# A change to a kernel

A Trainium2 kernel in raw Bass. Each change is traced through the code before it is run; then its result is given, and at the end why.

## The inputs

From the reference program:

~~~python
kernel_name = 'mk_seq_postln_d1_jaxref_r8_74b03e'
~~~

The reference program's inputs, by name, type and shape:

~~~text
L0_attn_x: float32 [8, 1024, 128]
L0_attn_Wq: float32 [128, 128]
L0_attn_bq: float32 [128]
L0_attn_Wk1: float32 [128, 128]
L0_attn_bk1: float32 [128]
L0_attn_Wk2: float32 [128, 128]
L0_attn_bk2: float32 [128]
L0_attn_Wv1: float32 [128, 128]
L0_attn_bv1: float32 [128]
L0_attn_Wv2: float32 [128, 128]
L0_attn_bv2: float32 [128]
L0_attn_g1: float32 [16]
L0_attn_g2: float32 [16]
L0_attn_g3: float32 [16]
L0_attn_g4: float32 [16]
L0_attn_ln_g: float32 [128]
L0_attn_ln_b: float32 [128]
L0_attn_Wo: float32 [128, 128]
L0_attn_bo: float32 [128]
L0_ffn_router_w: float32 [8, 128]
L0_ffn_router_b: float32 [8]
L0_ffn_w1: float32 [8, 128, 512]
L0_ffn_b1: float32 [8, 512]
L0_ffn_w2: float32 [8, 512, 128]
L0_ffn_b2: float32 [8, 128]
L0_ffn_gamma: float32 [128]
L0_ffn_beta: float32 [128]
~~~

## The kernel

This version passes the check below. Parts that the changes do not touch are left out, as marked.

~~~python
from contextlib import ExitStack
import concourse.bass as bass
from concourse import mybir
BATCHES, SEQ, C, HEADS, FF = 8, 1024, 128, 16, 512
HEAD = C // HEADS
EPS = 1e-5
TILE = 128
SEQ_TILES = SEQ // TILE
TILES = 4
GROUP = TILES * TILE
SEQ_GROUPS = SEQ // GROUP
# ... lines 12 to 18 stand in the diff
    f32r = mybir.dt.float32r
    ALU = mybir.AluOpType
    ACT = mybir.ActivationFunctionType
    x_v = x.rearrange("b (p t) c -> b p t c", t=SEQ_TILES)
    out_v = out.rearrange("b (p t) c -> b p t c", t=SEQ_TILES)
    ctx = ExitStack()
    with ctx:
        def sb(name, shape, dt=f32):
            return ctx.enter_context(nc.sbuf_tensor(name, shape, dt))
        def bank(name):
            return ctx.enter_context(nc.psum_tensor(name, [128, 512], f32))
        def sem(name):
            return ctx.enter_context(nc.semaphore(name))
        ident = sb("ident", [128, 128])
        ones = sb("ones", [128, 128])
        center = sb("center", [128, 2, 128])
        spread64 = sb("spread64", [128, 128], f32r)
        head_mask = sb("head_mask", [128, 128])
        w_raw = sb("w_raw", [128, 6, 128])
        AqT = sb("AqT", [128, XW])
        A_kv = sb("A_kv", [128, 5, 128])
        WoT = sb("WoT", [128, 128])
        Wog = sb("Wog", [128, 128])
# ... lines 42 to 50 stand in the diff
        u_rows = sb("u_rows", [128, 128])
# ... lines 52 to 57 left out
        beta_rows = sb("beta_rows", [128, C])
# ... lines 59 to 66 stand in the diff
        gv = sb("gv", [128, 2, 128])
# ... lines 68 to 79 left out
        xu = [sb(f"xu{i}", [128, TILES, C]) for i in range(2)]
# ... lines 81 to 102 left out
        res = [sb(f"res{i}", [128, TILES, C]) for i in range(2)]
        turn_ps = bank("turn_ps")
        z_ps = [bank("z_ps0"), bank("z_ps1")]
        up_ps = [bank("up_ps0"), bank("up_ps1"), bank("up_ps2")]
# ... lines 107 to 114 stand in the diff
        vec_turned = sem("vec_turned")
        cols_ready = sem("cols_ready")
# ... lines 117 to 123 stand in the diff
        kv_turned = sem("kv_turned")
# ... lines 125 to 136 stand in the diff
        s_done = sem("s_done")
        pt_done = sem("pt_done")
        p_done = sem("p_done")
        xT_done = sem("xT_done")
# ... lines 141 to 144 left out
        G_out = sem("G_out")
# ... lines 146 to 155 left out
        EV_out = sem("EV_out")
        S_out = sem("S_out")
# ... lines 158 to 160 left out
        PQlo_out = sem("PQlo_out")
# ... lines 162 to 186 left out
        xu_out = sem("xu_out")
# ... lines 188 to 193 left out
        def wait(eng, s, value):
            if isinstance(value, int) and value <= 0:
                return
            eng.wait_ge(s, value)
# ... lines 198 to 201 left out
        def y1_tile(t):
            return z_ps[t // 2][:, t % 2 * 256 + C:t % 2 * 256 + 256]
        def y1_pairs(i):
            return z_ps[i][:, :].rearrange("p (t c) -> p c t", c=2 * C)[:, C:2 * C, :]
        def y2_tile(t):
            return down_ps[:, t * C:(t + 1) * C]
        def y2_pairs(i):
# ... lines 209 to 222 stand in the diff
            eng.tensor_tensor(y2g[:, two_tiles, :], y2n[:, two_tiles, :], rows(gamma_rows[:, :], 2), ALU.mult).then_inc(end_y2g[h], 1)
# ... lines 224 to 235 stand in the diff
            eng.tensor_tensor(S12g[:, :, :], rows(S12[:, :], 2), gmask[:, 2:4, :], ALU.mult).then_inc(m_step, 1)
            wait(eng, m_step, k + 4)
            eng.tensor_tensor(M_half[:, :], T_sb[:, 0, :], T_sb[:, 1, :], ALU.add).then_inc(M_out, 1)
# ... lines 239 to 311 stand in the diff
                sp.wait_ge(end_res, h + 1)
                sp.dma_start(out_v[BATCHES - 1, :, t:t + 2, :], res[1][:, 2 * h:2 * h + 2, :]).then_inc(res_free[1], 16)
            sp.wait_ge(res_free[0], 16 * (BATCHES + 1))
            sp.wait_ge(res_free[1], 16 * (BATCHES + 2))
        @block.gpsimd
# ... lines 317 to 352 stand in the diff
                pool.tensor_tensor(mr4[:, :].rearrange("p (i t) -> p i t", t=2), two(st4, 1),
                                   rstd4[:, :].rearrange("p (i t) -> p i t", t=2), ALU.mult).then_inc(mr4_out, 1)
                wait(pool, mr4_out, m + 1)
# ... lines 356 to 362 stand in the diff
                if st.prev and not st.last:
                    wait(pool, y2n_out, n)
                    pool.tensor_tensor(y2g[:, :, :], y2n[:, :, :], rows(gamma_rows[:, :]), ALU.mult).then_inc(y2g_out, 1)
                    wait(pool, y2g_out, n)
                    wait(pool, x1beta_out, n)
                    wait(pool, res_out, n - 2)
                    pool.tensor_tensor(y3[(s - 1) % 2][:, :, :], y2g[:, :, :], x1beta[(s - 1) % 2][:, :, :], ALU.add).then_inc(y3_out, 1)
                if st.prev2 and not st.prep:
# ... lines 371 to 399 stand in the diff
            act.dma_start(bo_rows[:, :], spread(bo)).then_inc(bo_loaded, 16)
# ... lines 401 to 406 stand in the diff
                act.activation(lnb_wide[:, :], ones[:, :], ACT.Copy, scale=cols[:, 3:4]).then_inc(lnb_ready, 1)
                act.wait_ge(o_turned, 1)
# ... lines 409 to 415 stand in the diff
                wait(act, r1_out, m)
                for t in range(TILES):
                    if t % 2 == 0:
                        wait(act, z_done, m * 2 + (t // 2 + 1))
                    act.activation(z_sq[:, t, :], z_ps[t // 2][:, t % 2 * 256:t % 2 * 256 + C], ACT.Square,
                                   accum_out=z_sum[:, t:t + 1]).then_inc(sq_out, 1)
                wait(act, sq_out, m * TILES + TILES)
                std(z_sum[:, :], std1, std1_out, 1.0 / C)
            def PT_copy(b):
                wait(act, pt_done, b + 1)
                wait(act, p_done, b)
                act.activation(PT_sb[:, :], prep_ps[:, 0:XW], ACT.Copy).then_inc(PT_out, 1)
            def PQ_upper(b):
                wait(act, p_done, b + 1)
                wait(act, z_done, b * (SEQ_GROUPS * 2))
                act.activation(PQ_hi[:, :], prep_ps[:, :], ACT.Copy).then_inc(PQhi_out, 1)
            def result(m, buf, q):
                wait(act, nb4_out, m + 1)
                wait(act, res_free[buf], 16 * (q + 1))
                for t in range(TILES):
                    last = act.activation(res[buf][:, t, :], y3[buf][:, t, :], ACT.Identity,
                                          scale=rstd4[:, t:t + 1], bias=nb4[:, t:t + 1])
                last.then_inc(res_out, 1)
            def xT_upper(m):
                wait(act, xT_done, m + 1)
                wait(act, z_done, m * 2)
                wait(act, xTlo_out, m)
# ... lines 443 to 469 stand in the diff
                    relu(st, 2)
                    relu(st, 3)
# ... lines 472 to 491 stand in the diff
                    m = n + 1
                    wait(act, x1T_done, m + 1)
# ... lines 494 to 504 stand in the diff
                               bias=eps_col[:, :], scale=1.0 / C).then_inc(done, 1)
            half_std(st3, std3, 0, end_st3, end_std3)
            act.wait_ge(st4_out, GROUPS - 1)
            std(two(st4, 2), std4, std4_out, 1.0 / C)
            half_std(st3, std3, 1, end_st3, end_std3)
            result(GROUPS - 2, GROUPS % 2, BATCHES - 1)
            half_std(st4, std4, 0, end_st4, end_std4)
# ... lines 512 to 540 stand in the diff
                last.then_inc(done, 1)
            def normalize(dst, of_tile, st, rstd, done):
                for t in range(TILES):
                    last = dve.tensor_scalar(dst[:, t, :], of_tile(t), st[:, t // 2, 3 * (t % 2) + 1:3 * (t % 2) + 2],
                                             rstd[:, t:t + 1], ALU.subtract, ALU.mult)
                last.then_inc(done, 1)
            def split_w1():
                dve.wait_ge(ffn_rows, FFN_ROWS)
                dve.tensor_copy(w1_hi[:, :], w1_sb[:, :]).then_inc(w1_split, 1)
                dve.wait_ge(w1_split, 1)
                dve.tensor_tensor(w1_lo[:, :], w1_sb[:, :], w1_hi[:, :].bitcast(f32), ALU.subtract).then_inc(w1_split, 1)
            def xT_rest(m):
                wait(dve, xThi_out, m + 1)
                dve.tensor_tensor(xT_lo[:, :], turn_ps[:, :], xT_hi[:, :].bitcast(f32), ALU.subtract).then_inc(xTlo_out, 1)
            def PQ_rest(b):
                wait(dve, PQhi_out, b + 1)
                dve.tensor_tensor(PQ_lo[:, :], prep_ps[:, 0:256], PQ_hi[:, 0:256].bitcast(f32), ALU.subtract)
                dve.tensor_tensor(PQ_hi[64:128, 256:512], prep_ps[64:128, 256:512],
                                  PQ_hi[64:128, 256:512].bitcast(f32), ALU.subtract).then_inc(PQlo_out, 1)
# ... lines 560 to 567 left out
            def result_bias_here(m):
                dve.wait_ge(r4_out, m + 1)
                dve.scalar_tensor_tensor(out=nb4[:, :].rearrange("p (i t) -> p i t", t=2), in0=two(st4, 1), scalar=-1.0,
                                         in1=rstd4[:, :].rearrange("p (i t) -> p i t", t=2),
                                         op0=ALU.mult, op1=ALU.mult).then_inc(nb4_out, 1)
            def add_y2(n, s):
                wait(dve, down_done, n + 1)
# ... lines 575 to 589 stand in the diff
                    wait(dve, std3_out, n)
                    dve.reciprocal(rstd3[:, :], std3[:, :]).then_inc(r3_out, 1)
                    wait(dve, r3_out, n)
                    wait(dve, y2g_out, n - 1)
# ... lines 594 to 622 stand in the diff
                    dve.reciprocal(rstd1[:, :], std1[:, :]).then_inc(r1_out, 1)
                    wait(dve, r1_out, m + 1)
                    wait(dve, xu_out, m + 1)
                    for t in range(TILES):
                        last = dve.scalar_tensor_tensor(out=y1_tile(t), in0=y1_tile(t),
# ... lines 628 to 640 stand in the diff
                    wait(dve, std2_out, m + 1)
# ... lines 642 to 646 left out
                if st.last:
                    wait(dve, y2n_out, n)
                    dve.tensor_tensor(y2g[:, :, :], y2n[:, :, :], rows(gamma_rows[:, :]), ALU.mult).then_inc(y2g_out, 1)
# ... lines 650 to 657 stand in the diff
                    wait(dve, y2_out, n + 1)
                    stats(y2_pairs, st3, st3_out)
                if st.nxt:
                    m = n + 1
# ... lines 662 to 675 stand in the diff
                dve.wait_ge(down_done, GROUPS + h)
                dve.wait_ge(x1b2_out, GROUPS)
                own_ps = last_ps[h].rearrange("p (t c) -> p t c", c=C)
                dve.tensor_tensor(own_ps, own_ps,
                                  x1b2[own][:, half[h], :], ALU.add).then_inc(end_y2, 1)
# ... lines 681 to 716 left out
        def _(pe):
            def mm(o, lhsT, rhs, start=True, stop=True):
                return pe.matmul(o, lhsT, rhs, start=start, stop=stop)
            def keep_warm(times):
                for _ in range(times):
                    mm(down_ps[:, 0:128], ident[:, :], ident[:, :])
            def turn_kv():
                pe.wait_ge(kv_loaded, 16 * 4)
                for i in range(4):
                    last = pe.transpose(kv_ps[:, i, :], w_raw[:, i, :], ident[:, :])
                last.then_inc(kv_turned, 1)
            def turn_o():
                pe.wait_ge(qo_loaded, 16 * 2)
# ... lines 730 to 758 stand in the diff
                part = slice(k * 128, (k + 1) * 128)
                mm(up_ps[k % len(up_ps)][:, :], w1_hi[:, part], x1T_hi[:, :], start=True, stop=False)
                mm(up_ps[k % len(up_ps)][:, :], w1_lo[:, part], x1T_hi[:, :], start=False, stop=False)
                wait(pe, x1lo_out, n + 1)
# ... lines 763 to 777 stand in the diff
                mm(prep_ps[:, 0:256], PT_sb[:, 0:C], both)
                mm(prep_ps[:, 256:512], PT_sb[:, C:C + 1].to_broadcast([128, 128]), both).then_inc(p_done, 1)
            def ak_e(b):
                wait(pe, EV_out, b + 1)
                for j in range(2):
                    last = mm(prep_ps[:, j * 128:(j + 1) * 128], A_kv[:, 3 + j, :], E_sb[:, j, :])
                last.then_inc(s_done, 1)
            def turn_x1(m, more):
                wait(pe, x1_out, m + 1)
                wait(pe, xTlo_out, m + 2 if more else m + 1)
                for t in range(TILES):
                    last = pe.transpose(turn_ps[:, t * TILE:(t + 1) * TILE], x1[:, t, :], ident[:, :])
                last.then_inc(x1T_done, 1)
            def product(m, b, middle=None):
                wait(pe, PQlo_out, b + 1)
                wait(pe, x1_out, m)
                wait(pe, xTlo_out, m + 1)
                for t in range(TILES):
                    o = z_ps[t // 2][:, t % 2 * 256:t % 2 * 256 + 256]
                    part = slice(t * TILE, (t + 1) * TILE)
                    mm(o, spread64[:, :], PQ_hi[:, 256:512], start=True, stop=False)
                    mm(o, xT_hi[:, part], PQ_hi[:, 0:256], start=False, stop=False)
                    mm(o, xT_hi[:, part], PQ_lo[:, :], start=False, stop=False)
                    last = mm(o, xT_lo[:, part], PQ_hi[:, 0:256], start=False, stop=True)
                    if t % 2 == 1:
# ... lines 803 to 847 stand in the diff
                        to = last_ps[t // 2][:, t % 2 * C:(t % 2 + 1) * C] if st.last else down_ps[:, t * C:(t + 1) * C]
                        if t == 3 and st.nxt and not st.nxt2:
                            turn_x1(n + 1, False)
                        if t == 2 and st.prep:
                            attention_matrix(st.prepared())
                        for k in range(FCH):
                            if t == 2 and k == 2 and st.prep:
                                centered(st.prepared())
                            if t == 0:
                                wait(pe, relu_out, n * FCH + (k + 1))
                            last = mm(to, hT[:, k, t * TILE:(t + 1) * TILE], w2_sb[:, k, :],
                                      start=(k == 0), stop=(k == FCH - 1))
# ... lines 860 to 875 stand in the diff
# ... lines 876 to 891 left out
~~~

## The check

Each version is built for the chip and then run in the instruction-level simulator with its race detector on. The run must end, and the outputs must be finite and agree with the reference within bounds. A version can fail by a data race, a semaphore race, a deadlock, NaN or inf, wrong values, a read of memory that it has not written, or a refusal by the build. The simulator fills memory that was never written with NaN and refuses most reads of bytes that still belong to an earlier tile.

## Change 1, to the kernel above

~~~diff
--- before.py
+++ after.py
@@ -12,7 +12,7 @@
 GROUPS = BATCHES * SEQ_GROUPS
 FCH = FF // 128
 XW = C + 2
-PERIOD = 4
+EARLY = 5
 def build(nc, x, Wq, bq, Wk1, bk1, Wk2, bk2, Wv1, bv1, Wv2, bv2, g1, g2, g3, g4, ln_g, ln_b, Wo, bo,
           w1, b1, w2, b2, gamma, beta, out):
     f32 = mybir.dt.float32
@@ -42,9 +42,10 @@
         bv_rows = sb("bv_rows", [128, 2, 128])
         nbv_rows = sb("nbv_rows", [128, 2, 128])
         vec_rows = sb("vec_rows", [9, 128])
-        g_cols = sb("g_cols", [HEADS, 4])
-        head_sel = sb("head_sel", [HEADS, 128])
-        cols = sb("cols", [128, 13])
+        g_row = sb("g_row", [1, 4, HEADS])
+        scale_row = sb("scale_row", [1, 128])
+        cols = sb("cols", [128, 9])
+        g_rows = sb("g_rows", [128, 4, HEADS])
         gmask = sb("gmask", [128, 4, 128])
         lnb_wide = sb("lnb_wide", [128, 128])
         bo_rows = sb("bo_rows", [128, 128])
@@ -59,8 +60,8 @@
         eps_col = sb("eps_col", [128, 1])
         warm = sb("warm", [128, 1])
         minus = sb("minus", [128, TILES])
-        X = [sb(f"X{i}", [128, SEQ_TILES, XW]) for i in range(2)]
-        G_sb = sb("G_sb", [128, XW])
+        X = sb("X", [128, BATCHES, SEQ_TILES, XW])
+        G_sb = sb("G_sb", [128, BATCHES, XW])
         E_sb = sb("E_sb", [128, 2, 128])
         V_sb = sb("V_sb", [128, 2, 128])
         S_sb = sb("S_sb", [128, 2, 128])
@@ -107,8 +108,10 @@
         down_ps = bank("down_ps")
         prep_ps = bank("prep_ps")
         last_ps = [down_ps[:, 0:2 * C], prep_ps[:, 0:2 * C]]
-        early_ps = up_ps[2]
-        kv_ps = turn_ps[:, :].rearrange("p (j c) -> p j c", c=128)
+        vec_ps = z_ps[0][:, 0:73]
+        u_ps = z_ps[0][:, 128:256]
+        zw_ps = z_ps[1][:, 0:128]
+        kv_ps = z_ps[1][:, :].rearrange("p (j c) -> p j c", c=128)
         kv_loaded = sem("kv_loaded")
         bv_loaded = sem("bv_loaded")
         vec_loaded = sem("vec_loaded")
@@ -117,7 +120,7 @@
         bo_loaded = sem("bo_loaded")
         qo_loaded = sem("qo_loaded")
         ffn_rows = sem("ffn_rows")
-        x_loaded = [sem("x_loaded0"), sem("x_loaded1")]
+        x_loaded = [sem(f"x_loaded{b}") for b in range(BATCHES)]
         res_free = [sem("res_free0"), sem("res_free1")]
         const_set = sem("const_set")
         consts = sem("consts")
@@ -125,12 +128,14 @@
         o_turned = sem("o_turned")
         lnb_ready = sem("lnb_ready")
         WoT_ready = sem("WoT_ready")
+        center_ready = sem("center_ready")
         A_ready = sem("A_ready")
-        nbv_ready = sem("nbv_ready")
         u_done = sem("u_done")
         zw_done = sem("zw_done")
         zw_ready = sem("zw_ready")
+        nbv_ready = sem("nbv_ready")
         masks_ready = sem("masks_ready")
+        AqT_ready = sem("AqT_ready")
         u_ready = sem("u_ready")
         gram_done = sem("gram_done")
         ev_done = sem("ev_done")
@@ -209,14 +214,18 @@
             return down_ps[:, 2 * i * C:(2 * i + 2) * C].rearrange("p (t c) -> p c t", c=C)
         def y2_last(h, t):
             return last_ps[h][:, t * C:(t + 1) * C]
-        def column(v):
-            return v.rearrange("(p o) -> p o", o=1)
+        def row(v):
+            return v.rearrange("(o c) -> o c", o=1)
         def spread(v):
             return v.rearrange("(o c) -> o c", o=1).to_broadcast([128, C])
         def gram_bank(b):
-            return early_ps if isinstance(b, int) and b == 1 else prep_ps
+            return {1: up_ps[2], 2: up_ps[0], 3: up_ps[1], 4: up_ps[0]}.get(b, prep_ps)
+        def ev_bank(b):
+            return up_ps[2] if b == 1 else prep_ps
         def rows(t, n=TILES):
             return t.unsqueeze(1).to_broadcast([128, n, 128])
+        def head_cols():
+            return head_mask[:, :].rearrange("p (h j) -> p h j", j=HEAD).unsqueeze(1).to_broadcast([128, 4, HEADS, HEAD])
         def half_y3(eng, h):
             two_tiles, own = slice(2 * h, 2 * h + 2), (GROUPS - 1) % 2
             eng.wait_ge(end_y2n, h + 1)
@@ -224,12 +233,24 @@
             eng.wait_ge(end_y2g[h], 1)
             eng.wait_ge(x1beta_out, GROUPS)
             eng.tensor_tensor(y3[own][:, two_tiles, :], y2g[:, two_tiles, :], x1beta[own][:, two_tiles, :], ALU.add).then_inc(end_y3[h], 1)
+        def s_out(dve, b):
+            wait(dve, EV_out, b + 1)
+            wait(dve, s_done, b + 1)
+            for j in range(2):
+                last = dve.scalar_tensor_tensor(out=S_sb[:, j, :], in0=V_sb[:, 1 - j, :],
+                                                scalar=cols[:, j:j + 1],
+                                                in1=prep_ps[:, j * 128:(j + 1) * 128],
+                                                op0=ALU.mult, op1=ALU.add)
+            last.then_inc(S_out, 1)
         def prepare(eng, b):
-            wait(eng, EV_out, b + 1)
+            eng.wait_ge(EV_out, b + 1)
             wait(eng, pt_done, b)
+            eng.wait_ge(masks_ready, 1)
             k = b * 4
             eng.tensor_tensor(gv[:, :, :], V_sb[:, :, :], gmask[:, 0:2, :], ALU.mult).then_inc(m_step, 1)
-            wait(eng, S_out, b + 1)
+            if b == 0:
+                s_out(eng, 0)
+            eng.wait_ge(S_out, b + 1)
             eng.tensor_tensor(S12[:, :], S_sb[:, 0, :], S_sb[:, 1, :], ALU.mult).then_inc(m_step, 1)
             wait(eng, m_step, k + 2)
             eng.tensor_tensor(T_sb[:, :, :], S_sb[:, :, :], gv[:, :, :], ALU.mult).then_inc(m_step, 1)
@@ -239,73 +260,47 @@
             wait(eng, M_out, b * 2 + 1)
             eng.tensor_tensor(M_sb[:, :], M_half[:, :], S12g[:, 0, :], ALU.add).then_inc(M_out, 1)
         class Step:
-            def __init__(self, c, i=None):
-                self.c, self.i = c, i
-                self.s = c % PERIOD
-                self.n = c if i is None else i * PERIOD + c
+            def __init__(self, n):
+                self.n, self.s = n, n % 2
                 def has(k):
-                    return i is not None or 0 <= c + k < GROUPS
+                    return 0 <= n + k < GROUPS
                 self.cur, self.prev, self.prev2 = has(0), has(-1), has(-2)
-                self.last = i is None and c == GROUPS - 1
+                self.last = n == GROUPS - 1
                 self.nxt, self.nxt2 = has(1), has(2)
-                self.prep = c == -1 or (c != 0 and c % 2 == 0 and has(2))
-                self.gram = c != -1 and c % 2 == 1 and has(3)
+                self.prep = n == -1 or (n != 0 and n % 2 == 0 and has(2))
+                self.ready = 1 if n == 0 else self.prepared() if self.prep and n != -1 else None
+                self.gram = n % 2 == 1 and has(3) and self.seq(3) >= EARLY
             def prepared(self):
-                return 1 if self.c == -1 else self.seq(2)
+                return self.n + 2 if self.n < 0 else self.seq(2)
             def seq(self, k):
-                q = (self.c + k) // SEQ_GROUPS
-                return q if self.i is None else self.i * (PERIOD // SEQ_GROUPS) + q
-            def slot(self, k):
-                return ((self.s + k) // SEQ_GROUPS) % 2
-            def loads(self, k):
-                q = (self.c + k) // PERIOD + 1
-                return 16 * q if self.i is None else (self.i + q) * 16
-        def run_steps(eng, body):
-            first, loops = 2, (GROUPS - 5) // PERIOD
-            for c in range(-2, first):
-                body(Step(c))
-            with eng.Fori(0, loops) as i:
-                for c in range(first, first + PERIOD):
-                    body(Step(c, i))
-            for c in range(first + loops * PERIOD, GROUPS):
-                body(Step(c))
+                return (self.n + k) // SEQ_GROUPS
+        def run_steps(body):
+            for n in range(-2, GROUPS):
+                body(Step(n))
         VECTORS = 16 * (4 + 6)
         FFN_ROWS = 16 * 5
         block = ctx.enter_context(nc.Block())
         @block.sync
         def _(sp):
-            def load_x(b, slot):
-                sp.dma_start(X[slot][:, :, 0:C], x_v[b, :, :, :]).then_inc(x_loaded[slot], 16)
+            def load_x(b):
+                sp.dma_start(X[:, b, :, 0:C], x_v[b, :, :, :]).then_inc(x_loaded[b], 16)
             for g in range(SEQ_GROUPS):
                 sp.sem_inc(res_free[g], 16)
-            load_x(0, 0)
-            load_x(1, 1)
+            load_x(0)
+            for i, w in enumerate((Wk1, Wk2)):
+                sp.dma_start(w_raw[:, 2 + i, :], w[:, :]).then_inc(kv_loaded, 16)
+            for i, v in enumerate((bk1, bk2, ln_g, ln_b, bq)):
+                sp.dma_start(vec_rows[i:i + 1, :], row(v)).then_inc(vec_loaded, 16)
             for i, g in enumerate((g1, g3, g4, g2)):
-                sp.dma_start(g_cols[:, i:i + 1], column(g)).then_inc(vec_loaded, 16)
-            for i, v in enumerate((bk1, bk2, ln_g, ln_b, bq)):
-                sp.dma_start(vec_rows[i:i + 1, :], v.rearrange("(o c) -> o c", o=1)).then_inc(vec_loaded, 16)
+                sp.dma_start(g_row[:, i, :], row(g)).then_inc(vec_loaded, 16)
             sp.dma_start(vec_rows[5:9, :], b1[0, :].rearrange("(k c) -> k c", c=128)).then_inc(vec_loaded, 16)
+            for b in range(1, BATCHES):
+                load_x(b)
             def store(b):
-                for g in range(1 if isinstance(b, int) and b == BATCHES - 1 else SEQ_GROUPS):
+                for g in range(1 if b == BATCHES - 1 else SEQ_GROUPS):
                     wait(sp, res_out, b * SEQ_GROUPS + (g + 1))
-                    o = (out_v[b, :, :, :] if isinstance(b, int) else
-                         out_v[bass.ds(b, 1), :, :, :].rearrange("o p t c -> (o p) t c"))
-                    sp.dma_start(o[:, g * TILES:(g + 1) * TILES, :], res[g][:, :, :]).then_inc(res_free[g], 16)
-            def reload(b, slot):
-                wait(sp, xu_out, b * SEQ_GROUPS + SEQ_GROUPS)
-                wait(sp, xT_done, b * SEQ_GROUPS + SEQ_GROUPS)
-                sp.dma_start(X[slot][:, :, 0:C],
-                             x_v[b + 2, :, :, :] if isinstance(b, int) else
-                             x_v[bass.ds(b + 2, 1), :, :, :].rearrange("o p t c -> (o p) t c")
-                             ).then_inc(x_loaded[slot], 16)
-            reload(0, 0)
-            reload(1, 1)
-            store(0)
-            with sp.Fori(0, (BATCHES - 4) // 2) as i:
-                for k in range(2):
-                    reload(i * 2 + (k + 2), k)
-                    store(i * 2 + (k + 1))
-            for b in range(BATCHES - 3, BATCHES):
+                    sp.dma_start(out_v[b, :, g * TILES:(g + 1) * TILES, :], res[g][:, :, :]).then_inc(res_free[g], 16)
+            for b in range(BATCHES):
                 store(b)
             for h in range(2):
                 t = TILES + 2 * h
@@ -317,36 +312,35 @@
         def _(pool):
             pool.memset(ident[:, :], 0.0).then_inc(const_set, 1)
             pool.memset(head_mask[:, :], 1.0).then_inc(const_set, 1)
-            pool.memset(head_sel[:, :], 1.0 / (SEQ * SEQ)).then_inc(const_set, 1)
             pool.wait_ge(const_set, 1)
             pool.affine_select(out=ident[:, :], in_=ident[:, :], compare_op=ALU.not_equal, fill=1.0, base=0,
                                pattern=[[-1, 128]], channel_multiplier=1).then_inc(consts, 1)
-            for i in range(2):
-                pool.memset(X[i][:, :, C:C + 1], 1.0)
-                pool.memset(X[i][:, :, C + 1:XW], 0.0)
+            pool.memset(X[:, :, :, C:C + 1], 1.0)
+            pool.memset(X[:, :, :, C + 1:XW], 0.0)
             pool.memset(ones[:, :], 1.0)
             pool.memset(center[:, 0, :], -1.0 / C)
             pool.memset(eps_col[:, :], EPS)
             pool.memset(minus[:, :], -1.0)
+            pool.memset(scale_row[:, :], 1.0 / (SEQ * SEQ))
             pool.memset(AqT[:, C + 1:XW], 0.0).then_inc(consts, 1)
-            pool.wait_ge(const_set, 3)
+            pool.wait_ge(const_set, 2)
             blocks = head_mask[:, :].rearrange("p (h j) -> p h j", j=HEAD)
             pool.affine_select(out=blocks, in_=blocks, compare_op=ALU.is_ge, fill=0.0, base=0,
                                pattern=[[-HEAD, HEADS], [0, HEAD]], channel_multiplier=1).then_inc(const_set, 1)
-            pool.affine_select(out=head_sel[:, :], in_=head_sel[:, :], compare_op=ALU.is_ge, fill=0.0, base=0,
-                               pattern=[[1, 128]], channel_multiplier=-HEAD).then_inc(const_set, 1)
-            pool.wait_ge(const_set, 5)
+            pool.wait_ge(const_set, 3)
             pool.affine_select(out=blocks, in_=blocks, compare_op=ALU.is_ge, fill=0.0, base=HEAD - 1,
-                               pattern=[[HEAD, HEADS], [0, HEAD]], channel_multiplier=-1)
-            pool.affine_select(out=head_sel[:, :], in_=head_sel[:, :], compare_op=ALU.is_ge, fill=0.0, base=HEAD - 1,
-                               pattern=[[-1, 128]], channel_multiplier=HEAD).then_inc(consts, 1)
+                               pattern=[[HEAD, HEADS], [0, HEAD]], channel_multiplier=-1).then_inc(const_set, 1)
             for i, w in enumerate((Wo, Wq)):
                 pool.dma_start(w_raw[:, 4 + i, :], w[:, :]).then_inc(qo_loaded, 16)
             for dst, v in ((b2_rows, b2[0, :]), (beta_rows, beta), (gamma_rows, gamma)):
                 pool.dma_start(dst[:, :], spread(v)).then_inc(ffn_rows, 16)
             pool.dma_start(w1_sb[:, :], w1[0, :, :]).then_inc(ffn_rows, 16)
             pool.dma_start(w2_sb[:, :, :], w2[0, :, :].rearrange("(k p) c -> p k c", p=128)).then_inc(ffn_rows, 16)
-            pool.wait_ge(masks_ready, 1)
+            pool.wait_ge(const_set, 4)
+            pool.wait_ge(cols_ready, 1)
+            pool.tensor_tensor(gmask[:, :, :].rearrange("p i (h j) -> p i h j", j=HEAD),
+                               g_rows[:, :, :].unsqueeze(3).to_broadcast([128, 4, HEADS, HEAD]),
+                               head_cols(), ALU.mult).then_inc(masks_ready, 1)
             def result_bias(m):
                 wait(pool, r4_out, m + 1)
                 wait(pool, res_out, m)
@@ -356,7 +350,7 @@
                 pool.tensor_tensor(nb4[:, :], mr4[:, :], minus[:, :], ALU.mult).then_inc(nb4_out, 1)
             def body(st):
                 n, s = st.n, st.s
-                if st.prep and st.c >= 0:
+                if st.prep and st.n >= 0:
                     prepare(pool, st.prepared())
                     if st.prev2:
                         result_bias(n - 2)
@@ -371,29 +365,29 @@
                     result_bias(n - 2)
                 if st.nxt2:
                     m = n + 2
-                    slot, g = st.slot(2), s % 2
-                    wait(pool, x_loaded[slot], st.loads(2))
-                    if st.c == -2:
+                    b, g = st.seq(2), s
+                    pool.wait_ge(x_loaded[b], 16)
+                    if st.n == -2:
                         pool.wait_ge(u_ready, 1)
                     wait(pool, y1_out, m - 1)
-                    pool.tensor_tensor(xu[s % 2][:, :, :], X[slot][:, g * TILES:(g + 1) * TILES, 0:C],
+                    pool.tensor_tensor(xu[s % 2][:, :, :], X[:, b, g * TILES:(g + 1) * TILES, 0:C],
                                        rows(u_rows[:, :]), ALU.add).then_inc(xu_out, 1)
-                if st.c == -1:
+                if st.n == -1:
                     prepare(pool, 1)
                 if st.nxt:
                     m = n + 1
                     wait(pool, x1_out, m + 1)
-                    if st.c == -1:
+                    if st.n == -1:
                         pool.wait_ge(ffn_rows, FFN_ROWS)
                     wait(pool, y2_out, m - 1)
                     pool.tensor_tensor(x1b2[(s + 1) % 2][:, :, :], x1[:, :, :], rows(b2_rows[:, :]), ALU.add).then_inc(x1b2_out, 1)
                     wait(pool, y3_out, m - 1)
                     pool.tensor_tensor(x1beta[(s + 1) % 2][:, :, :], x1[:, :, :], rows(beta_rows[:, :]), ALU.add).then_inc(x1beta_out, 1)
-            run_steps(pool, body)
+            run_steps(body)
             half_y3(pool, 0)
         @block.scalar
         def _(act):
-            for i, w in enumerate((Wv1, Wv2, Wk1, Wk2)):
+            for i, w in enumerate((Wv1, Wv2)):
                 act.dma_start(w_raw[:, i, :], w[:, :]).then_inc(kv_loaded, 16)
             for i, v in enumerate((bv1, bv2)):
                 act.dma_start(bv_rows[:, i, :], spread(v)).then_inc(bv_loaded, 16)
@@ -401,6 +395,10 @@
             act.wait_ge(consts, 2)
             act.activation(warm[:, :], eps_col[:, :], ACT.Sqrt)
             act.activation(spread64[:, :], ones[:, :], ACT.Copy, scale=1.0 / 64)
+            def less_bv():
+                act.wait_ge(bv_loaded, 16 * 2)
+                act.activation(nbv_rows[:, 0, :], bv_rows[:, 1, :], ACT.Copy, scale=float(SEQ))
+                act.activation(nbv_rows[:, 1, :], bv_rows[:, 0, :], ACT.Copy, scale=float(SEQ)).then_inc(nbv_ready, 1)
             def output_weights():
                 act.wait_ge(consts, 2)
                 act.wait_ge(cols_ready, 1)
@@ -409,7 +407,7 @@
                 act.activation(WoT[:, :], down_ps[:, 0:128], ACT.Copy).then_inc(WoT_ready, 1)
                 act.activation(Wog[:, :], down_ps[:, 0:128], ACT.Copy, scale=cols[:, 2:3]).then_inc(WoT_ready, 1)
                 act.wait_ge(zw_done, 1)
-                act.activation(center[:, 1, :], up_ps[1][:, 0:C], ACT.Copy).then_inc(zw_ready, 1)
+                act.activation(center[:, 1, :], zw_ps, ACT.Copy).then_inc(zw_ready, 1)
             def std(src, dst, done, scale):
                 act.activation(dst[:, :], src, ACT.Sqrt, bias=eps_col[:, :], scale=scale).then_inc(done, 1)
             def squares(m):
@@ -443,27 +441,26 @@
                 act.activation(xT_hi[:, :], turn_ps[:, :], ACT.Copy).then_inc(xThi_out, 1)
             def gram_out(b):
                 wait(act, gram_done, b + 1)
-                wait(act, ev_done, b)
-                wait(act, EV_out, b)
-                act.activation(G_sb[:, :], gram_bank(b)[:, 0:XW], ACT.Copy).then_inc(G_out, 1)
+                act.activation(G_sb[:, b, :], gram_bank(b)[:, 0:XW], ACT.Copy).then_inc(G_out, 1)
             def relu(st, k):
                 n = st.n
                 wait(act, up_done, n * FCH + (k + 1))
                 act.activation(hT[:, k, :], up_ps[k % len(up_ps)][:, :], ACT.Relu, bias=cols[:, 5 + k:6 + k]).then_inc(relu_out, 1)
             def body(st):
                 n, s = st.n, st.s
-                if st.c == -2:
+                if st.n == -2:
                     gram_out(0)
+                    less_bv()
                     xT_upper(0)
                     output_weights()
                     gram_out(1)
                 if st.prev:
                     wait(act, st3_out, n)
                     std(two(st3, 2), std3, std3_out, 1.0 / C)
-                if st.nxt and st.c != 0:
+                if st.nxt:
                     squares(n + 1)
                 if st.cur:
-                    if st.c == 0:
+                    if st.n == 0:
                         act.wait_ge(ffn_rows, FFN_ROWS)
                     relu(st, 0)
                     relu(st, 1)
@@ -472,20 +469,20 @@
                 if st.prev2:
                     wait(act, st4_out, n - 1)
                     std(two(st4, 2), std4, std4_out, 1.0 / C)
-                if st.c == -1:
+                if st.n == -1:
                     xT_upper(1)
+                    gram_out(2)
+                    gram_out(3)
                 if st.nxt:
                     wait(act, st2_out, n + 2)
                     wait(act, r2_out, n + 1)
                     std(two(st2, 2), std2, std2_out, 1.0 / C)
-                if st.nxt2 and st.c >= 0:
+                if st.nxt2 and st.n >= 0:
                     xT_upper(n + 2)
                 if st.prep:
                     PT_copy(st.prepared())
-                if st.c == -1:
-                    squares(1)
-                elif st.prep:
-                    PQ_upper(st.prepared())
+                if st.ready is not None:
+                    PQ_upper(st.ready)
                 if st.prev2:
                     result(n - 2, s % 2, st.seq(-2))
                 if st.nxt:
@@ -494,11 +491,11 @@
                     wait(act, up_done, m * FCH)
                     wait(act, x1lo_out, m)
                     act.activation(x1T_hi[:, :], turn_ps[:, :], ACT.Copy).then_inc(x1hi_out, 1)
-                if st.c == -1:
-                    PQ_upper(1)
+                if st.n == -1:
+                    gram_out(4)
                 if st.gram:
                     gram_out(st.seq(3))
-            run_steps(act, body)
+            run_steps(body)
             def half_std(stats, dst, h, ready, done):
                 act.wait_ge(ready, h + 1)
                 act.activation(dst[:, 2 * h:2 * h + 2], stats[:, h, 2:6:3], ACT.Sqrt,
@@ -512,29 +509,24 @@
             half_std(st4, std4, 1, end_st4, end_std4)
         @block.vector
         def _(dve):
-            dve.wait_ge(consts, 1)
+            dve.wait_ge(consts, 2)
+            dve.tensor_tensor(center[:, 0, :], center[:, 0, :], ident[:, :], ALU.add).then_inc(center_ready, 1)
             dve.wait_ge(kv_turned, 1)
             dve.tensor_tensor(A_kv[:, 0:2, :], kv_ps[:, 0:2, :], rows(ident[:, :], 2), ALU.add)
             dve.tensor_tensor(A_kv[:, 2, :], kv_ps[:, 0, :], ident[:, :], ALU.add)
             dve.tensor_tensor(A_kv[:, 3:5, :], kv_ps[:, 2:4, :], rows(ident[:, :], 2), ALU.add).then_inc(A_ready, 1)
-            dve.wait_ge(consts, 3)
-            dve.tensor_tensor(center[:, 0, :], center[:, 0, :], ident[:, :], ALU.add)
-            dve.wait_ge(bv_loaded, 16 * 2)
-            dve.tensor_scalar(nbv_rows[:, 0, :], bv_rows[:, 1, :], float(SEQ), None, ALU.mult)
-            dve.tensor_scalar(nbv_rows[:, 1, :], bv_rows[:, 0, :], float(SEQ), None, ALU.mult).then_inc(nbv_ready, 1)
+            dve.wait_ge(vec_turned, 1)
+            dve.tensor_copy(g_rows[:, :, :].rearrange("p i h -> p (i h)"), vec_ps[:, 9:73])
+            dve.tensor_copy(cols[:, :], vec_ps[:, 0:9]).then_inc(cols_ready, 1)
             def factors():
-                dve.wait_ge(vec_turned, 1)
-                dve.tensor_copy(cols[:, :], up_ps[0][:, 0:13]).then_inc(cols_ready, 1)
                 dve.wait_ge(cols_ready, 1)
-                for i in range(4):
-                    dve.tensor_scalar(gmask[:, i, :], head_mask[:, :], cols[:, 9 + i:10 + i], None, ALU.mult)
                 dve.tensor_copy(AqT[:, C:C + 1], cols[:, 4:5])
                 dve.wait_ge(qo_loaded, 16 * 2)
-                dve.tensor_tensor(AqT[:, 0:C], w_raw[:, 5, :], ident[:, :], ALU.add).then_inc(masks_ready, 1)
+                dve.tensor_tensor(AqT[:, 0:C], w_raw[:, 5, :], ident[:, :], ALU.add).then_inc(AqT_ready, 1)
             def u_row():
                 dve.wait_ge(u_done, 1)
                 dve.wait_ge(bo_loaded, 16)
-                dve.tensor_tensor(u_rows[:, :], up_ps[0][:, 0:C], bo_rows[:, :], ALU.add).then_inc(u_ready, 1)
+                dve.tensor_tensor(u_rows[:, :], u_ps, bo_rows[:, :], ALU.add).then_inc(u_ready, 1)
             def stats(of_pair, st, done):
                 for i in range(TILES // 2):
                     last = dve.bn_stats(st[:, i, :], of_pair(i))
@@ -575,15 +567,6 @@
                 wait(dve, x1b2_out, n + 1)
                 dve.tensor_tensor(down_ps[:, :].rearrange("p (t c) -> p t c", c=C), down_ps[:, :].rearrange("p (t c) -> p t c", c=C),
                                   x1b2[s % 2][:, :, :], ALU.add).then_inc(y2_out, 1)
-            def s_out(b):
-                wait(dve, EV_out, b + 1)
-                wait(dve, s_done, b + 1)
-                for j in range(2):
-                    last = dve.scalar_tensor_tensor(out=S_sb[:, j, :], in0=V_sb[:, 1 - j, :],
-                                                    scalar=cols[:, j:j + 1],
-                                                    in1=prep_ps[:, j * 128:(j + 1) * 128],
-                                                    op0=ALU.mult, op1=ALU.add)
-                last.then_inc(S_out, 1)
             def body(st):
                 n, s = st.n, st.s
                 if st.prev:
@@ -594,29 +577,32 @@
                     normalize(y2n, y2_tile, st3, rstd3, y2n_out)
                 if st.prep:
                     b = st.prepared()
-                    if st.c == -2:
-                        dve.wait_ge(nbv_ready, 1)
                     wait(dve, ev_done, b + 1)
                     wait(dve, s_done, b)
                     wait(dve, M_out, b * 2)
+                    if b == 0:
+                        dve.wait_ge(bv_loaded, 16 * 2)
                     dve.scalar_tensor_tensor(out=E_sb[:, :, :].rearrange("p j c -> p (j c)"),
                                              in0=bv_rows[:, 0:2, :].rearrange("p j c -> p (j c)"),
-                                             scalar=G_sb[:, C:C + 1], in1=gram_bank(b)[:, 0:256],
+                                             scalar=G_sb[:, b, C:C + 1], in1=ev_bank(b)[:, 0:256],
                                              op0=ALU.mult, op1=ALU.add)
-                    dve.tensor_tensor(V_sb[:, :, :].rearrange("p j c -> p (j c)"), gram_bank(b)[:, 256:512],
+                    if b == 0:
+                        dve.wait_ge(nbv_ready, 1)
+                    dve.tensor_tensor(V_sb[:, :, :].rearrange("p j c -> p (j c)"), ev_bank(b)[:, 256:512],
                                       nbv_rows[:, :, :].rearrange("p j c -> p (j c)"), ALU.add).then_inc(EV_out, 1)
-                if st.c == -2:
+                if st.n == -2:
                     factors()
                 if st.prev2:
                     y3_stats(n - 2, s % 2)
-                if st.prep:
-                    s_out(st.prepared())
-                if st.c == -2:
-                    dve.wait_ge(masks_ready, 1)
+                if st.n == -1:
+                    split_w1()
+                if st.prep and st.n != -2:
+                    s_out(dve, st.prepared())
+                if st.n == -2:
                     prepare(dve, 0)
+                    u_row()
                     xT_rest(0)
-                    u_row()
-                    split_w1()
+                    PQ_rest(0)
                 if st.nxt:
                     m = n + 1
                     wait(dve, std1_out, m + 1)
@@ -628,13 +614,11 @@
                                                         scalar=rstd1[:, t:t + 1], in1=xu[(s + 1) % 2][:, t, :],
                                                         op0=ALU.mult, op1=ALU.add)
                     last.then_inc(y1_out, 1)
-                    if st.c == -1:
-                        xT_rest(1)
                     wait(dve, y1_out, m + 1)
                     stats(y1_pairs, st2, st2_out)
                 if st.prev2:
                     result_factors(n - 2)
-                if st.nxt2 and st.c >= 0:
+                if st.nxt2 and st.n >= -1:
                     xT_rest(n + 2)
                 if st.nxt:
                     m = n + 1
@@ -650,8 +634,8 @@
                     wait(dve, y2g_out, n)
                     wait(dve, res_out, n - 2)
                     dve.tensor_tensor(y3[(s - 1) % 2][:, :, :], y2g[:, :, :], x1beta[(s - 1) % 2][:, :, :], ALU.add).then_inc(y3_out, 1)
-                if st.prep and st.c != -1:
-                    PQ_rest(st.prepared())
+                if st.ready is not None and st.n >= 0:
+                    PQ_rest(st.ready)
                 if st.cur and st.nxt2:
                     add_y2(n, s)
                 if st.cur and not st.prep and st.nxt2:
@@ -662,14 +646,12 @@
                     wait(dve, x1hi_out, m + 1)
                     wait(dve, up_done, m * FCH)
                     dve.tensor_tensor(x1T_lo[:, :], turn_ps[:, :], x1T_hi[:, :].bitcast(f32), ALU.subtract).then_inc(x1lo_out, 1)
-                if st.c == -1:
-                    PQ_rest(1)
                 if st.cur and not st.nxt2 and not st.last:
                     add_y2(n, s)
                 if st.cur and (st.prep or not st.nxt2) and not st.last:
                     wait(dve, y2_out, n + 1)
                     stats(y2_pairs, st3, st3_out)
-            run_steps(dve, body)
+            run_steps(body)
             half = [slice(0, 2), slice(2, 4)]
             own = (GROUPS - 1) % 2
             def half_y2(h):
@@ -730,29 +712,29 @@
                 pe.transpose(down_ps[:, 0:128], w_raw[:, 4, :], ident[:, :]).then_inc(o_turned, 1)
             def turn_vectors():
                 pe.wait_ge(vec_loaded, VECTORS)
-                pe.wait_ge(consts, 3)
-                pe.transpose(up_ps[0][:, 0:9], vec_rows[:, :], ident[0:9, 0:9])
-                mm(up_ps[0][:, 9:13], head_sel[:, :], g_cols[:, :]).then_inc(vec_turned, 1)
+                pe.transpose(vec_ps[:, 0:9], vec_rows[:, :], ident[0:9, 0:9])
+                mm(vec_ps[:, 9:73], scale_row[:, :], g_row[:, :, :].rearrange("p i h -> p (i h)")).then_inc(vec_turned, 1)
             def output_rows():
                 pe.wait_ge(lnb_ready, 1)
                 pe.wait_ge(WoT_ready, 2)
-                mm(up_ps[0][:, 0:C], lnb_wide[:, :], WoT[:, :]).then_inc(u_done, 1)
-                pe.wait_ge(nbv_ready, 1)
-                mm(up_ps[1][:, 0:C], center[:, 0, :], Wog[:, :]).then_inc(zw_done, 1)
-            def gram(b, loads, slot, middle, at=SEQ_TILES // 2):
-                wait(pe, x_loaded[slot], loads)
-                bank = gram_bank(b)
-                if bank is prep_ps:
-                    wait(pe, PQlo_out, b)
-                for t in range(SEQ_TILES):
-                    if t == at:
-                        middle()
-                    last = mm(bank[:, 0:XW], X[slot][:, t, 0:C], X[slot][:, t, :],
+                mm(u_ps, lnb_wide[:, :], WoT[:, :]).then_inc(u_done, 1)
+                pe.wait_ge(center_ready, 1)
+                mm(zw_ps, center[:, 0, :], Wog[:, :]).then_inc(zw_done, 1)
+            def gram(b, tiles):
+                pe.wait_ge(x_loaded[b], 16)
+                if b == 4:
+                    pe.wait_ge(G_out, 3)
+                if b >= EARLY:
+                    pe.wait_ge(PQlo_out, b)
+                for t in tiles:
+                    last = mm(gram_bank(b)[:, 0:XW], X[:, b, t, 0:C], X[:, b, t, :],
                               start=(t == 0), stop=(t == SEQ_TILES - 1))
-                last.then_inc(gram_done, 1)
+                if tiles[-1] == SEQ_TILES - 1:
+                    last.then_inc(gram_done, 1)
             def up(n, k):
-                if isinstance(n, int) and n == 0:
+                if n == 0:
                     pe.wait_ge(w1_split, 2)
+                    pe.wait_ge(G_out, EARLY)
                 wait(pe, x1hi_out, n + 1)
                 if k >= len(up_ps):
                     wait(pe, relu_out, n * FCH + (k - len(up_ps) + 1))
@@ -763,15 +745,16 @@
                 mm(up_ps[k % len(up_ps)][:, :], w1_hi[:, part], x1T_lo[:, :], start=False, stop=True).then_inc(up_done, 1)
             def gram_av(b):
                 wait(pe, G_out, b + 1)
-                mm(gram_bank(b)[:, 0:256], G_sb[:, 0:C], A_kv[:, 0:2, :].rearrange("p j c -> p (j c)"))
-                mm(gram_bank(b)[:, 256:512], G_sb[:, C:C + 1].to_broadcast([128, 128]),
+                mm(ev_bank(b)[:, 0:256], G_sb[:, b, 0:C], A_kv[:, 0:2, :].rearrange("p j c -> p (j c)"))
+                mm(ev_bank(b)[:, 256:512], G_sb[:, b, C:C + 1].to_broadcast([128, 128]),
                    A_kv[:, 1:3, :].rearrange("p j c -> p (j c)")).then_inc(ev_done, 1)
             def attention_matrix(b):
                 wait(pe, M_out, (b + 1) * 2)
+                pe.wait_ge(AqT_ready, 1)
                 mm(prep_ps[:, 0:XW], M_sb[:, :], AqT[:, :], start=True, stop=False)
                 mm(prep_ps[:, C:C + 1], S12g[:, 1, :], ones[:, 0:1], start=False, stop=True).then_inc(pt_done, 1)
             def centered(b):
-                if isinstance(b, int) and b == 0:
+                if b == 0:
                     pe.wait_ge(zw_ready, 1)
                 wait(pe, PT_out, b + 1)
                 both = center[:, :, :].rearrange("p j c -> p (j c)")
@@ -803,45 +786,58 @@
                         last.then_inc(z_done, 1)
                     if t == 1 and middle is not None:
                         middle()
-            def turn_x(m, loads, slot, g):
-                wait(pe, x_loaded[slot], loads)
+            def turn_x(m):
+                b, g = m // SEQ_GROUPS, m % SEQ_GROUPS
+                pe.wait_ge(x_loaded[b], 16)
                 wait(pe, x1lo_out, m - 1)
                 for t in range(TILES):
-                    last = pe.transpose(turn_ps[:, t * TILE:(t + 1) * TILE], X[slot][:, g * TILES + t, 0:C], ident[:, :])
+                    last = pe.transpose(turn_ps[:, t * TILE:(t + 1) * TILE], X[:, b, g * TILES + t, 0:C], ident[:, :])
                 last.then_inc(xT_done, 1)
             def body(st):
                 n, s = st.n, st.s
-                if st.c == -2:
+                if st.n == -2:
                     pe.wait_ge(consts, 1)
-                    keep_warm(8)
+                    keep_warm(12)
                     pe.wait_ge(consts, 2)
-                    gram(0, 16, 0, turn_kv, at=2)
+                    gram(0, range(0, 4))
+                    turn_kv()
+                    gram(0, range(4, SEQ_TILES))
+                    turn_vectors()
                     pe.wait_ge(A_ready, 1)
                     gram_av(0)
-                    turn_x(0, 16, 0, 0)
+                    turn_x(0)
                     turn_o()
-                    turn_vectors()
-                if st.c == -1:
+                    ak_e(0)
+                    output_rows()
+                    gram(1, range(SEQ_TILES))
+                    attention_matrix(0)
+                    centered(0)
+                    return
+                if st.n == -1:
                     gram_av(1)
+                    gram(2, range(0, 3))
                     product(0, 0, lambda: ak_e(1))
-                elif st.nxt and st.c != 0:
+                    turn_x(1)
+                    gram(2, range(3, SEQ_TILES))
+                    gram(3, range(SEQ_TILES))
+                    attention_matrix(1)
+                    gram(4, range(0, 4))
+                    centered(1)
+                    turn_x1(0, True)
+                    gram(4, range(4, SEQ_TILES))
+                    return
+                if st.nxt:
                     product(n + 1, st.seq(1), (lambda: gram_av(st.prepared())) if st.prep else None)
                 if st.cur:
                     up(n, 0)
-                if st.prep and st.c != -1:
+                if st.prep:
                     ak_e(st.prepared())
                 if st.cur:
                     up(n, 1)
                     up(n, 2)
                     up(n, 3)
-                if st.c == -2:
-                    output_rows()
-                    gram(1, 16, 1, lambda: None)
-                elif st.nxt2:
-                    turn_x(n + 2, st.loads(2), st.slot(2), s % 2)
-                if st.c == -1:
-                    keep_warm(9)
-                    product(1, 0, lambda: attention_matrix(1))
+                if st.nxt2:
+                    turn_x(n + 2)
                 if st.cur:
                     wait(pe, y2n_out, n)
                     for t in range(TILES):
@@ -860,16 +856,13 @@
                         if t == 1 and st.last:
                             last.then_inc(down_done, 1)
                     last.then_inc(down_done, 1)
-                if st.c == -2:
-                    attention_matrix(0)
-                    centered(0)
                 if st.gram:
-                    gram(st.seq(3), st.loads(3), st.slot(3), lambda: turn_x1(n + 1, True))
+                    gram(st.seq(3), range(0, SEQ_TILES // 2))
+                    turn_x1(n + 1, True)
+                    gram(st.seq(3), range(SEQ_TILES // 2, SEQ_TILES))
                 elif st.nxt and st.nxt2:
                     turn_x1(n + 1, True)
-                if st.c == -1:
-                    centered(1)
-            run_steps(pe, body)
+            run_steps(body)
 _ATTN = ['x', 'Wq', 'bq', 'Wk1', 'bk1', 'Wk2', 'bk2', 'Wv1', 'bv1', 'Wv2', 'bv2', 'g1', 'g2', 'g3', 'g4',
          'ln_g', 'ln_b', 'Wo', 'bo']
 _FFN = ['w1', 'b1', 'w2', 'b2', 'gamma', 'beta']
~~~

### Trace

1. Hunks in order.
- Constants: `PERIOD` becomes `EARLY = 5`.
- Buffers: `g_row` [1,4,16], `scale_row` [1,128] and `g_rows` replace `g_cols` and `head_sel`; `cols` shrinks to 9 columns. `X` holds all 8 batches and `G_sb` has a slice per batch.
- PSUM: `vec_ps` and `u_ps` go in `z_ps[0]`, `zw_ps` and `kv_ps` in `z_ps[1]`. Early grams use the `up_ps` banks.
- Semaphores: eight `x_loaded`, new `center_ready` and `AqT_ready`; `masks_ready` moves to Pool.
- `s_out` is hoisted; `prepare(0)` calls it.
- `Step` is unrolled over n=-2..15. SP loads all 8 batches of `X` without reloads.
- Pool builds `gmask`; ACT computes `nbv_rows`; squares(1) and PQ(1) move to n=0, PQ_rest(0) to n=-2.
- PE's first two steps are written out.

2. Step flags. n=-2: prep, b=0, ready=0. n=-1: prep, b=1, ready None. n=0: no prep, ready=1. n=2,4,...,12: b=2..7, ready=b. n=14 has no has(2), so no prep. Gram runs at n=7,9,11 for b=5,6,7; grams 0 to 4 run in the first two steps. Each batch gets one gram, one PT_copy and one PQ_upper.

3. Loads. `vec_loaded` gets 5+4+1=10 DMAs, matching `VECTORS` = 160. `kv_loaded` gets two from SP and two from ACT, 64. Each `x_loaded[b]` has one DMA and a wait for the full 16. X columns C and C+1 are Pool memsets before `consts` 2, which PE awaits. `scale_row` is set before that same increment. X grows by 24,960 bytes per partition and G_sb by 3,640. The full total cannot be formed, but visible tensors are 2 to 8 KiB each against about 208 KiB.

4. Is `gmask` the same value? Formerly it was head_mask times g_i[p//8]/SEQ². Now a K=1 matmul gives g_i[h]/SEQ² on every partition, and `head_cols()` keeps only h = p//8. Same. Pool operands are in SBUF, with three free dims at most. Pool awaits `const_set` 4 (two memsets, two selects) and `cols_ready`; the g_rows copy precedes the cols copy on DVE's FIFO. `pool.wait_ge(const_set, 4)` also answers the Trainium skill's warning about Q7 cores not being ordered. Readers await `masks_ready` in `prepare`.

5. Startup banks. kv_ps in z_ps[1]: DVE reads it, then `A_ready`, which PE awaits before going on to zw_ps. vec_ps in z_ps[0]: is u_ps written while DVE still reads vec_ps? Same bank, so a collision is possible. `output_rows` awaits `lnb_ready`, behind ACT's `act.wait_ge(cols_ready, 1)`, which follows both copies. Clear. z_ps[0] next gets product(0), behind `PQlo_out` 1; PQ_rest(0) is later than u_row in DVE's FIFO. zw_ps is read before `zw_ready`, which centered(0) awaits.

6. n=-2 for a cycle. PE: gram(0), turn_kv, turn_vectors, gram_av(0) on G_out 1, turn_x(0), turn_o, ak_e(0) on EV_out 1, output_rows, gram(1), attention_matrix(0) on M_out 2, centered(0).
- ACT: gram_out(0), less_bv, xT_upper(0), output weights up to zw_done, gram_out(1), PT_copy(0), PQ_upper(0).
- DVE: EV(0) needs bv_loaded, ev_done 1 and nbv_ready; factors; prepare(0) with s_out(0) on s_done 1; u_row; xT_rest(0); PQ_rest(0).
- Pool: gmask, then xu(0) on u_ready.
Every wait is on something earlier in another queue or in the engine's own. AqT is covered by `pe.wait_ge(AqT_ready, 1)`.

7. prepare(0) inserts s_out between gv and S12. `m_step` still counts 1 and 2 for them, and S12 awaits `S_out` 1. `cols` was awaited in factors() on the same engine. Only DVE reaches `s_out`, so Pool never touches PSUM.

8. n=-1. gram_av(1) on G_out 2 overwrites up_ps[2], which gram_out(1) has read. gram(2) tiles 0-2 enter up_ps[0]; product(0) uses other banks, so no `first_mm` in another group clears its bits. ak_e(1) writes prep_ps after PQlo_out 1, and PQ_upper(0) is earlier still. turn_x(1) waits for turn_ps only on `x1lo_out` 0: can it overwrite turn_ps while xT_rest(0) reads? Product(0) before it waited `wait(pe, xTlo_out, m + 1)`, 1. Closed. ACT's xT_upper(1) awaits z_done 2, so xT_hi is free, and xT_rest(1) follows xThi_out 2.

9. gram(4) reuses up_ps[0] after G_out 3. ACT issues gram_out(2) and (3) before std2; PE issues these grams without needing std2. Then attention_matrix(1) needs M_out 4 from Pool: prepare(1) needs EV_out 2, S_out 2, pt_done 1, all available. centered(1) needs PT_out 2, and ACT's PT_copy(1) precedes its x1T wait. turn_x1(0) needs x1_out 1 and xTlo_out 2; DVE gives both. gram_out(4) is ACT's last entry at gram_done 5. No cycle.

10. n=0. product(1) reads PQ of batch 0; PQ_upper(1) awaits z_done 4, so PQ_hi is not overwritten early, and PQ_rest(1) follows PQhi_out 2. Meanwhile prep_ps keeps centered(1), as nothing else writes there until gram_av(2) at n=2 inside product(3), which waited PQlo_out 2. up(0,k) overwrites up0..2: `pe.wait_ge(G_out, EARLY)` covers the grams, and EV(1)'s read of up_ps[2] ended before M_out 4. split_w1 on DVE supplies w1_split 2.

11. Removed waits: gram_out lost `ev_done` and `EV_out`. They protected a single G_sb; now each batch has its own slice, and gram_av awaits G_out b+1.

12. Middle and end. n=7: gram(5) writes prep_ps after PQlo_out 5, given by PQ_rest(4) at n=6; ACT does x1T then gram_out(5), the order in which PE issues them. n=12: b=7 uses G_out 8 from n=11. n=13 turns x group 15; n=14 and 15 load nothing. Stores: res_free[0] ends at 16+8·16=144, and res_free[1] at 16+7·16+32=160, the values SP awaits.

13. Weighing. No fault has surfaced. The riskiest new access is the EV and gram data in the up_ps banks before up(0), closed by `G_out` 5 plus M_out 4 ahead of it; next is u_ps sharing a bank with vec_ps, closed by `lnb_ready`. Left-out lines remain a small risk. The forecast is a pass.

Verdict before the run: it passes the check (chance of passing: 86 in 100).

### Result

The version passed the check. It also gave the right result on a Trainium2 chip.

## Why change 1 passed

A near version failed with a data race:

~~~text
RaceCondition: Single-core race (core 0)
READ(bv_rows) without proper synchronization with prior op WRITE(bv_rows) that updates bv_loaded to 16, but this READ only waited on bv_loaded >= 0. The prior op is SDMA packets on HWDGE queue of Activation (qActDynamicHW) engines 0,1,2,3,4,5,6,7,8,9,10,11,12,13,14,15 (#2 on engine 0).
Prior Instruction I-515 : ACT DMACopy out=[dt.float32@bv_rows_set:[[256, 128], [1, 128]]] in=[dt.float32@in_L0_attn_bv1_set:[[0, 128], [1, 128]]] queue=qActDynamicHW mode=Copy oob_is_err=True cce_op=AluOpType.bypass single_packet=False ant_dge_precooked=True  update:S[bv_loaded]+=16
[cut]
~~~

From that version to this one:

~~~diff
--- before.py
+++ after.py
@@ -581,9 +581,12 @@
                     wait(dve, s_done, b)
                     wait(dve, M_out, b * 2)
+                    if b == 0:
+                        dve.wait_ge(bv_loaded, 16 * 2)
                     dve.scalar_tensor_tensor(out=E_sb[:, :, :].rearrange("p j c -> p (j c)"),
                                              in0=bv_rows[:, 0:2, :].rearrange("p j c -> p (j c)"),
                                              scalar=G_sb[:, b, C:C + 1], in1=ev_bank(b)[:, 0:256],
                                              op0=ALU.mult, op1=ALU.add)
-                    dve.wait_ge(nbv_ready, 1)
+                    if b == 0:
+                        dve.wait_ge(nbv_ready, 1)
                     dve.tensor_tensor(V_sb[:, :, :].rearrange("p j c -> p (j c)"), ev_bank(b)[:, 256:512],
                                       nbv_rows[:, :, :].rearrange("p j c -> p (j c)"), ALU.add).then_inc(EV_out, 1)
~~~

The easiest place to break was the first use of `bv_rows` on VectorE. The passing kernel computed `nbv_rows` on VectorE behind `dve.wait_ge(bv_loaded, 16 * 2)`, and that wait also covered the later E addition. The change moves this work to ScalarE's `less_bv()`, so VectorE loses the wait but still reads `in0=bv_rows[:, 0:2, :]`.

The new version restores it with `if b == 0: dve.wait_ge(bv_loaded, 16 * 2)` before the read. Two loads of 16 make 32, and later batches follow on the same engine.

The near version lacks that line. Its `dve.wait_ge(nbv_ready, 1)` stands after the E read, too late to order it. The message names `bv_rows`, the load of `bv1` on the Activation queue, and a READ that "only waited on bv_loaded >= 0". The printed part does not name the reading instruction; the E `scalar_tensor_tensor` is the read that the diff puts behind the new wait, and the other printed reader, `less_bv()`, has its own. Putting the `nbv_ready` wait under `b == 0` drops only repeats of a wait already met.

The deciding rule is in the message and in the Trainium skill on DMA: only the full semaphore count shows that the data has landed. The near version on a chip: not run.

The trace in hindsight. The forecast was right. Step 6 came closest, with "EV(0) needs bv_loaded, ev_done 1 and nbv_ready", but as a cycle check; it never asked which removed wait had protected `bv_rows`, and step 13 ranked other accesses as riskiest.

Step 1, "PQ_rest(0) to n=-2", is false: it already ran at -2 and only moves earlier within that step. Step 3, "visible tensors are 2 to 8 KiB each", is false: `ident` takes 512 bytes per partition and `X` 33,280.

The pass settles step 3's open space total and, for this simulated run, step 13's doubt over left-out lines.

To carry over. When work that held the only wait for a DMA load moves to another engine, list every read of that buffer left on the old engine and check that a wait for the full count, or for a signal that another engine gives behind its own wait for the full count, stands before the first of them.
